# DLRM tower: embedding lookups, field-product layer and three-layer perceptron

A Trainium2 kernel in raw Bass, and a series of changes to it. Each change is traced through the code, then its result is given.

The kernel is hand-scheduled: every engine has its own instruction block, and printed semaphores order all traffic between them. Nine tables are gathered by indirect DMA, while the seven tables of `ONE_HOT` are cut into 64 chunks of 125 rows. For each chunk the vector engine writes a one-hot matrix into the ring `onehot`, the tensor engine multiplies it with `parts` into one of two PSUM banks, and `take_rows` reduces a finished table into `e_all`. This is done once per batch half: the first half runs before the main loop, the second is spread over its first steps by `late_lookups`. The main loop takes eight groups of 256 rows through spread, transpose, product with `x0`, contraction and the three layers.

## The inputs

The reference program's inputs, by name, type and shape:

~~~text
dense_ctx: float32 [2048, 16]
ids: int32 [2048, 16]
tbl_0: float32 [12500, 16]
tbl_1: float32 [1250, 16]
tbl_2: float32 [1000, 16]
tbl_3: float32 [1250, 16]
tbl_4: float32 [12500, 16]
tbl_5: float32 [125000, 16]
tbl_6: float32 [125000, 16]
tbl_7: float32 [125000, 16]
tbl_8: float32 [1250, 16]
tbl_9: float32 [1000, 16]
tbl_10: float32 [12500, 16]
tbl_11: float32 [1000, 16]
tbl_12: float32 [1250, 16]
tbl_13: float32 [12500, 16]
tbl_14: float32 [1250, 16]
tbl_15: float32 [1250, 16]
r_x0: float32 [2048, 39, 16]
W_top1: float32 [272, 512]
b_top1: float32 [512]
W_top2: float32 [512, 256]
b_top2: float32 [256]
W_top3: float32 [256, 1]
L0_rec_w: float32 [16, 16, 16]
L0_rec_alpha: float32 [624, 16]
L0_rec_hv: float32 [16, 16, 1]
~~~

## The kernel

This version passes the check below.

~~~python
from contextlib import ExitStack
import numpy as np
import concourse.bass as bass
from concourse import mybir
F32 = mybir.dt.float32
F32R = mybir.dt.float32r
F16 = mybir.dt.float16
BF16 = mybir.dt.bfloat16
I32 = mybir.dt.int32
ALU = mybir.AluOpType
ACT = mybir.ActivationFunctionType
AX_X = mybir.AxisListType.X
P = 128
VOCAB = [12500, 1250, 1000, 1250, 12500, 125000, 125000, 125000, 1250, 1000, 12500, 1000, 1250, 12500, 1250, 1250]
B, F, H, D, K = 2048, 39, 16, 16, 16
S = len(VOCAB)
E = S * D
REP = F
BLOCK = S * D
J = 8
ONE_HOT = [2, 9, 11, 1, 3, 8, 12]
GATHERED = [s for s in range(S) if s not in ONE_HOT]
RC = 125
CHUNKS = [VOCAB[s] // RC for s in ONE_HOT]
CHUNK0 = [sum(CHUNKS[:n]) for n in range(len(ONE_HOT))]
NCHUNK = sum(CHUNKS)
PARTS = 3
TILES = B // P
HALF = B // 2
HT = HALF // P
GB = 256
TPG = GB // P
SLOTS = 6
GROUPS = B // GB
HP = H // 2
F8 = -(-F // 8)
FM = 32
MC = J // 2
NC = MC + 1
EXW = MC * P + P
XLP = (NC + 1) // 2
N1, N2 = 512, 256
DC = 16
def first_value(f):
    return BLOCK * f // REP
def spread_runs():
    runs = []
    for lo, hi in ((0, FM), (FM, F)):
        for odd in (0, 1):
            fs = list(range(lo + odd, hi, 2))
            while fs:
                n = 1
                while n < len(fs) and first_value(fs[n]) == first_value(fs[0]) + 13 * n:
                    n += 1
                n -= n > 1 and first_value(fs[n - 1]) + J > E
                width = min(J, E - first_value(fs[0]))
                runs.append((fs[0], n, first_value(fs[0]), width))
                fs = fs[n:]
    return runs
RUNS = spread_runs()
NSMALL = len(ONE_HOT)
LOOKUPS = [(n, c) for n in range(NSMALL) for c in range(CHUNKS[n])]
LATE_STEPS = 12
def late_lookups(step):
    if not 0 <= step < LATE_STEPS:
        return range(0)
    return range(NCHUNK * step // LATE_STEPS, NCHUNK * (step + 1) // LATE_STEPS)
def shape_constants():
    e = np.arange(F * BLOCK).reshape(F, D, D)
    first = np.array([first_value(f) for f in range(F)])[:, None, None, None]
    slot = (e[:, :, None, :] // REP) == first + np.arange(J)[None, None, :, None]
    slot_mask = np.zeros((F8 * 8, D, P), np.float32)
    slot_mask[0:F] = slot.reshape(F, D, P)
    slot_mask = slot_mask.reshape(F8, P, P).transpose(1, 0, 2).reshape(P, F8 * P)
    slot_block = (np.arange(P)[:, None] // D == np.arange(J)[None]).astype(np.float32)
    rows = np.arange(P)
    half = np.stack([rows // FM % 2 == 0, rows // FM % 2 == 1, rows // 64 == 0, rows // 64 == 1], 1)
    table_row = np.concatenate([np.arange(P)[:, None] * c + np.arange(c) for c in CHUNKS], 1)
    return slot_mask, np.concatenate([slot_block, half, table_row], 1).astype(np.float32)
def dlrm_tower(nc, ids, ids_t, small_tables, tables, x0_g, dense_t, alpha, w_hv, w1z, w1d, w2, b2, w3,
               slot_mask, masks, y):
    with ExitStack() as ctx:
        def sb(name, shape, dt=F32):
            return ctx.enter_context(nc.sbuf_tensor(name, shape, dt))
        def sem(name):
            return ctx.enter_context(nc.semaphore(name))
        ident = sb("ident", [P, P])
        ids_sb = sb("ids_sb", [P, TILES, S], I32)
        e_all = sb("e_all", [P, TILES * E])
        spread = sb("spread", [P, 2, TPG, EXW])
        xl = sb("xl", [P, 2, NC, GB])
        x0_main = sb("x0_main", [P, 2, HP, GB])
        x0_last = sb("x0_last", [P, 2, HP, GB])
        prod = sb("prod", [P, NC, HP, GB])
        coef = sb("coef", [P, NC, HP, 2 * K])
        z_sb = sb("z_sb", [P, 2, 2, GB])
        h1_sb = sb("h1_sb", [P, N1 // P, GB])
        h2_sb = sb("h2_sb", [P, N2 // P, GB])
        y_sb = sb("y_sb", [P, GROUPS, GB // 4])
        dense_sb = sb("dense_sb", [P, B], F32R)
        w1z_sb = sb("w1z_sb", [P, 2, N1])
        w1d_sb = sb("w1d_sb", [P, N1], F32R)
        w2_sb = sb("w2_sb", [P, N1 // P, N2])
        b2_sb = sb("b2_sb", [P, N2 // P])
        w3_sb = sb("w3_sb", [P, N2 // P])
        masks_sb = sb("masks_sb", [P, J + 4 + NCHUNK])
        block_sb, half_sb, row_sb = masks_sb[:, 0:J], masks_sb[:, J:J + 4], masks_sb[0:RC, J + 4:J + 4 + NCHUNK]
        parts = sb("parts", [RC, NCHUNK, PARTS, D], BF16)
        ids_h = sb("ids_h", [RC, NSMALL, B], F16)
        onehot = sb("onehot", [RC, SLOTS, HALF], BF16)
        alpha_sb = sb("alpha_sb", [P, F8, K])
        w_hv_sb = sb("w_hv_sb", [P, K * H + K])
        wh_sb = sb("wh_sb", [P, K, H])
        bsum_sb = sb("bsum_sb", [P, F + 1, K])
        arena = prod[:, :, :, :].rearrange("p c h b -> p (c h b)")
        at = [0]
        def early(n):
            at[0] += n
            assert at[0] <= NC * HP * GB
            return arena[:, at[0] - n:at[0]]
        mask_sb = early(F8 * P)
        alpha_block = early(F8 * 8 * K).rearrange("p (c f k) -> p c f k", c=F8, f=8)
        wblock = early(K * J * H).rearrange("p (k j h) -> p k j h", k=K, j=J)
        blast = early(K * 2 * 8 * J).rearrange("p (k h f j) -> p k h f j", k=K, h=2, j=J)
        table_sb = early(NCHUNK * D)[0:RC, :].rearrange("p (c d) -> p c d", d=D)
        rest_sb = early(NCHUNK * D)[0:RC, :].rearrange("p (c d) -> p c d", d=D)
        ids_i = early(2 * HALF)[0:RC, :].bitcast(I32).rearrange("p (a b) -> p a b", a=2)
        dense_f = [spread[:, a, :, :].rearrange("p t c -> p (t c)")[:, 0:HALF] for a in range(2)]
        w1d_f = z_sb[:, 0, :, :].rearrange("p a b -> p (a b)")
        bank = [ctx.enter_context(nc.psum_tensor(f"bank{i}", [P, 512], F32)) for i in range(8)]
        z_ps = bank[0:2]
        t_ps = bank[2:4]
        h1_ps = bank[4:6]
        h2_ps = h1_ps[1]
        y_ps = h1_ps[0]
        look_ps = bank[6:8]
        b_ps, c_ps, c4_ps = bank[0:2], bank[2], bank[3]
        prep_in = sem("prep_in")
        masks_in = sem("masks_in")
        coef_in = sem("coef_in")
        table_in = sem("table_in")
        mlp_in = sem("mlp_in")
        pads_done = sem("pads_done")
        dense_in = sem("dense_in")
        dense_zeroed = sem("dense_zeroed")
        dense_high = sem("dense_high")
        dense_low = sem("dense_low")
        ident_done = sem("ident_done")
        ids_in = sem("ids_in")
        staged = [sem(f"staged{i}") for i in range(2)]
        ids_ready = sem("ids_ready")
        wh_done = sem("wh_done")
        alpha_spread = sem("alpha_spread")
        bsum_done = sem("bsum_done")
        bsum_copied = sem("bsum_copied")
        lhs_done = sem("lhs_done")
        c_done = sem("c_done")
        coef_done = sem("coef_done")
        split_step = sem("split_step")
        onehot_ready = sem("onehot_ready")
        onehot_used = sem("onehot_used")
        looked_up = sem("looked_up")
        gathered = [sem(f"gathered{i}") for i in range(2)]
        x0_in = [sem(f"x0_in{i}") for i in range(2)]
        spread_ready = sem("spread_ready")
        transposed = sem("transposed")
        xl_ready = sem("xl_ready")
        product_ready = sem("product_ready")
        contracted = sem("contracted")
        z_ready = sem("z_ready")
        h1_summed = sem("h1_summed")
        h1_ready = sem("h1_ready")
        h2_summed = sem("h2_summed")
        h2_ready = sem("h2_ready")
        y_summed = sem("y_summed")
        y_ready = sem("y_ready")
        stored = sem("stored")
        PREP_LOADS, MLP_LOADS, X0_LOADS, DENSE_LOADS = 2, 4, 4, 12
        block = ctx.enter_context(nc.Block())
        @block.sync
        def _(sp):
            sp.dma_start(masks_sb[:, :], masks).then_inc(masks_in, 16)
            sp.dma_start(alpha_sb[:, :, :], alpha.rearrange("(c p) k -> p c k", p=P)).then_inc(prep_in, 16)
            sp.dma_start(mask_sb, slot_mask).then_inc(prep_in, 16)
            sp.dma_start(w_hv_sb[:, :], w_hv.unsqueeze(0).broadcast_to([J, D, K * H + K])).then_inc(coef_in, 16)
            sp.dma_start(table_sb, small_tables.rearrange("p (c d) -> p c d", d=D)).then_inc(table_in, 16)
            sp.wait_ge(dense_zeroed, 3)
            for q in range(4):
                rows = slice(32 * q, 32 * q + DC + 1)
                for a in range(2):
                    sp.dma_start(dense_f[a][rows, :], dense_t[:, a * HALF:(a + 1) * HALF]).then_inc(dense_in, 16)
                sp.dma_start(w1d_f[rows, :], w1d).then_inc(dense_in, 16)
            def load_x0(g, p):
                if g >= 2:
                    sp.wait_ge(product_ready, NC * (g - 1))
                mine = x0_g[g:g + 1]
                for j in range(2):
                    sp.dma_start(x0_main[64 * j:64 * j + 2 * FM, p, :, :],
                                 mine[0, :, 0:FM, :]).then_inc(x0_in[p], 16)
                for odd in range(2):
                    sp.dma_start(x0_last[64 * odd:64 * odd + 64, p, :, :],
                                 mine[0, odd, FM:FM + 8, :].unsqueeze(1).broadcast_to(
                                     [8, J, HP * GB])).then_inc(x0_in[p], 16)
            load_x0(0, 0)
            load_x0(1, 1)
            sp.dma_start(w1z_sb[:, :, :], w1z.rearrange("(a p) n -> p a n", p=P)).then_inc(mlp_in, 16)
            sp.dma_start(w2_sb[:, :, :], w2.rearrange("(a p) n -> p a n", p=P)).then_inc(mlp_in, 16)
            sp.dma_start(w3_sb[:, :], w3.rearrange("(a p) n -> p (a n)", p=P),
                         allow_slow_non_contiguous=True).then_inc(mlp_in, 16)
            for g in range(2, GROUPS):
                load_x0(g, g % 2)
            sp.wait_ge(y_ready, GROUPS)
            sp.dma_start(y.rearrange("(g q b) a -> q g (b a)", g=GROUPS, q=4), y_sb[0:97:32, :, :]).then_inc(stored, 16)
            sp.wait_ge(stored, 16)
        @block.gpsimd
        def _(pool):
            pool.dma_start(ids_sb[:, :, :], ids.rearrange("(t p) s -> p t s", p=P)).then_inc(ids_in, 16)
            pool.memset(ident[:, :], 0.0).then_inc(ident_done, 1)
            pool.wait_ge(ident_done, 1)
            pool.affine_select(out=ident[:, :], in_=ident[:, :], compare_op=ALU.not_equal, fill=1.0, base=0,
                               pattern=[[-1, P]], channel_multiplier=1).then_inc(ident_done, 1)
            pool.wait_ge(ids_in, 16)
            per_group = 16 * TPG * len(GATHERED)
            for g in range(GROUPS):
                if g >= 2:
                    pool.wait_ge(gathered[g % 2], per_group * (g // 2))
                for t in range(g * TPG, (g + 1) * TPG):
                    for s in GATHERED:
                        pool.indirect_dma_start(
                            out=e_all[:, t * E + s * D:t * E + (s + 1) * D], out_offset=None,
                            in_=tables[s], in_offset=bass.IndirectOffsetOnAxis(ap=ids_sb[:, t, s:s + 1], axis=0),
                        ).then_inc(gathered[g % 2], 16)
        @block.scalar
        def _(act):
            def stage_ids(i):
                n, a = i % NSMALL, i // NSMALL
                act.dma_start(ids_i[:, i % 2, :], ids_t[n:n + 1, a * HALF:(a + 1) * HALF].broadcast_to(
                    [RC, HALF])).then_inc(staged[i % 2], 16)
            def cast_ids(i):
                n, a = i % NSMALL, i // NSMALL
                act.wait_ge(staged[i % 2], 16 * (i // 2 + 1))
                act.activation(ids_h[:, n, a * HALF:(a + 1) * HALF], ids_i[:, i % 2, :], ACT.Copy).then_inc(ids_ready, 1)
                if i + 2 < 2 * NSMALL:
                    act.wait_ge(ids_ready, i + 1)
                    stage_ids(i + 2)
            stage_ids(0)
            stage_ids(1)
            act.dma_start(b2_sb[:, :], b2.rearrange("(a p) -> p a", p=P), allow_slow_non_contiguous=True).then_inc(mlp_in, 16)
            for i in range(NSMALL):
                cast_ids(i)
            act.wait_ge(dense_in, 16 * DENSE_LOADS)
            for a in range(2):
                act.activation(dense_sb[:, a * HALF:(a + 1) * HALF], dense_f[a], ACT.Copy).then_inc(dense_high, 1)
            act.activation(w1d_sb[:, :], w1d_f, ACT.Copy).then_inc(dense_high, 1)
            for i in range(NSMALL, 2 * NSMALL):
                cast_ids(i)
            def spread_group(g, p):
                act.wait_ge(gathered[p], 16 * TPG * len(GATHERED) * (g // 2 + 1))
                act.wait_ge(looked_up, NSMALL * (g // (GROUPS // 2) + 1))
                last = None
                for f0, count, i0, width in RUNS:
                    for odd in range(2):
                        src = window(g, i0, count, width)
                        if f0 < FM:
                            dst = spread[:, p, :, 0:MC * P].rearrange("p t (j h f) -> p t j h f", j=J, h=2)[
                                :, :, 0:width, odd, f0:f0 + 2 * count - 1:2]
                        else:
                            dst = spread[:, p, :, MC * P:EXW].rearrange("p t (h f j) -> p t h f j", h=2, f=8)[
                                :, :, odd, f0 - FM:f0 - FM + 2 * count - 1:2, 0:width].rearrange("p t f j -> p t j f")
                        last = act.activation(dst, src, ACT.Copy)
                last.then_inc(spread_ready, 1)
            def window(g, i0, count, width):
                first = e_all[:, g * TPG * E + i0:g * TPG * E + i0 + 1]
                return bass.AP(first.tensor, first.offset, [list(first.ap[0]), [E, TPG], [1, width], [13, count]])
            def copy_xl(g, p):
                for i in range(XLP):
                    act.wait_ge(transposed, XLP * g + (i + 1))
                    n = min(2, NC - 2 * i)
                    act.activation(xl[:, p, 2 * i:2 * i + n, :],
                                   t_ps[(p + i) % 2][:, 0:n * GB].rearrange("p (a b) -> p a b", a=n),
                                   ACT.Copy).then_inc(xl_ready, 1)
            def relu1(m):
                for i in range(2):
                    act.wait_ge(h1_summed, 2 * m + (i + 1))
                    act.activation(h1_sb[:, 2 * i:2 * i + 2, :],
                                   h1_ps[i][:, :].rearrange("p (a b) -> p a b", a=2), ACT.Relu).then_inc(h1_ready, 1)
            def relu2(m):
                act.wait_ge(h2_summed, m + 1)
                for a in range(2):
                    act.activation(h2_sb[:, a, :], h2_ps[:, a * GB:(a + 1) * GB], ACT.Relu,
                                   bias=b2_sb[:, a:a + 1]).then_inc(h2_ready, 1)
            def copy_y(m):
                act.wait_ge(y_summed, m + 1)
                act.activation(y_sb[:, m, :], y_ps[:, 0:GB // 4], ACT.Copy).then_inc(y_ready, 1)
            def copy_z(g, p):
                act.wait_ge(contracted, NC * (g + 1))
                act.activation(z_sb[:, p, :, :], z_ps[p][:, :].rearrange("p (a b) -> p a b", a=2),
                               ACT.Copy).then_inc(z_ready, 1)
            act.wait_ge(pads_done, 1)
            act.wait_ge(mlp_in, 16 * MLP_LOADS)
            spread_group(0, 0)
            copy_xl(0, 0)
            spread_group(1, 1)
            for g in range(GROUPS):
                p = g % 2
                if g < GROUPS - 1:
                    copy_xl(g + 1, 1 - p)
                if g > 0:
                    relu1(g - 1)
                if g < GROUPS - 2:
                    spread_group(g + 2, p)
                if g > 0:
                    relu2(g - 1)
                    copy_y(g - 1)
                copy_z(g, p)
            relu1(GROUPS - 1)
            relu2(GROUPS - 1)
            copy_y(GROUPS - 1)
        @block.vector
        def _(dve):
            for a in range(2):
                dve.memset(dense_f[a], 0.0).then_inc(dense_zeroed, 1)
            dve.memset(w1d_f, 0.0).then_inc(dense_zeroed, 1)
            def split_dense():
                dve.wait_ge(dense_high, 3)
                for a in range(2):
                    cols = slice(a * HALF, (a + 1) * HALF)
                    dve.tensor_tensor(dense_sb[64:P, cols], dense_f[a][64:P, :], dense_sb[64:P, cols],
                                      ALU.subtract).then_inc(dense_low, 1)
                for q in (32, 96):
                    dve.tensor_tensor(w1d_sb[q:q + 32, :], w1d_f[q:q + 32, :], w1d_sb[q:q + 32, :],
                                      ALU.subtract).then_inc(dense_low, 1)
                dve.wait_ge(dense_low, 4)
                pads = spread[:, :, :, MC * P:EXW].rearrange("p a t (h c) -> p (a t) h c", h=2)
                dve.memset(pads[:, :, :, (F - FM) * J - 1:64], 0.0).then_inc(pads_done, 1)
            def split_tables():
                dve.wait_ge(table_in, 16)
                dve.tensor_copy(parts[:, :, 0, :], table_sb).then_inc(split_step, 1)
                dve.wait_ge(split_step, 1)
                dve.tensor_tensor(rest_sb, table_sb, parts[:, :, 0, :], ALU.subtract).then_inc(split_step, 1)
                dve.wait_ge(split_step, 2)
                dve.tensor_copy(parts[:, :, 1, :], rest_sb).then_inc(split_step, 1)
                dve.wait_ge(split_step, 3)
                dve.tensor_tensor(parts[:, :, 2, :], rest_sb, parts[:, :, 1, :], ALU.subtract).then_inc(split_step, 1)
            def spread_alpha():
                dve.wait_ge(prep_in, 16 * PREP_LOADS)
                dve.tensor_tensor(alpha_block, alpha_sb[:, :, :].unsqueeze(2).broadcast_to([P, F8, 8, K]),
                                  block_sb.unsqueeze(1).unsqueeze(3).broadcast_to([P, F8, 8, K]),
                                  ALU.mult).then_inc(alpha_spread, 1)
            def coef_operands():
                dve.wait_ge(coef_in, 16)
                dve.tensor_tensor(wh_sb[:, :, :], w_hv_sb[:, 0:K * H].rearrange("p (k h) -> p k h", k=K),
                                  w_hv_sb[:, K * H:].unsqueeze(2).broadcast_to([P, K, H]), ALU.mult).then_inc(wh_done, 1)
                dve.wait_ge(wh_done, 1)
                dve.tensor_tensor(wblock, wh_sb[:, :, :].unsqueeze(2).broadcast_to([P, K, J, H]),
                                  block_sb.unsqueeze(1).unsqueeze(3).broadcast_to([P, K, J, H]),
                                  ALU.mult).then_inc(lhs_done, 1)
                dve.wait_ge(bsum_done, 1)
                dve.tensor_copy(bsum_sb[:, 0:FM, :],
                                b_ps[0][:, :].rearrange("p (f k) -> p f k", k=K)).then_inc(bsum_copied, 1)
                dve.tensor_copy(bsum_sb[:, FM:FM + 8, :],
                                b_ps[1][:, 0:8 * K].rearrange("p (f k) -> p f k", k=K)).then_inc(bsum_copied, 1)
                dve.wait_ge(bsum_copied, 2)
                for h in range(2):
                    dve.tensor_tensor(
                        blast[:, :, h, :, :], bsum_sb[:, FM:FM + 8, :].rearrange("p f k -> p k f").unsqueeze(3).broadcast_to([P, K, 8, J]),
                        block_sb.unsqueeze(1).unsqueeze(2).broadcast_to([P, K, 8, J]), ALU.mult).then_inc(lhs_done, 1)
            def copy_coef():
                dve.wait_ge(c_done, 1)
                for h in range(2):
                    dve.tensor_scalar(
                        coef[:, 0:MC, :, h * K:(h + 1) * K].rearrange("p c a k -> p (c a) k"),
                        c_ps[:, :].rearrange("p (k c) -> p c k", k=K), half_sb[:, h:h + 1], None,
                        ALU.mult).then_inc(coef_done, 1)
                    dve.tensor_scalar(
                        coef[:, MC, :, h * K:(h + 1) * K],
                        c4_ps[:, 0:K * H].rearrange("p (k a h) -> p h a k", k=K, h=2)[:, h], half_sb[:, 2 + h:3 + h], None,
                        ALU.mult).then_inc(coef_done, 1)
            def make_onehot(a, i):
                n, c = LOOKUPS[i]
                at = a * NCHUNK + i
                if at >= SLOTS:
                    dve.wait_ge(onehot_used, at - SLOTS + 1)
                if c == 0:
                    dve.wait_ge(ids_ready, a * NSMALL + n + 1)
                dve.tensor_scalar(onehot[:, at % SLOTS, :], ids_h[:, n, a * HALF:(a + 1) * HALF],
                                  row_sb[:, i:i + 1], None, ALU.is_equal).then_inc(onehot_ready, 1)
            def take_rows(a, n):
                dve.wait_ge(onehot_used, a * NCHUNK + CHUNK0[n] + CHUNKS[n])
                s = ONE_HOT[n]
                dve.tensor_reduce(
                    e_all[:, :].rearrange("p (t i) -> p t i", i=E)[:, a * HT:(a + 1) * HT, s * D:(s + 1) * D],
                    look_ps[(a * NSMALL + n) % 2][:, 0:HT * PARTS * D].rearrange("p (t c d) -> p t d c", t=HT, c=PARTS),
                    AX_X, ALU.add).then_inc(looked_up, 1)
            def lookup_step(a, i):
                make_onehot(a, i)
                n, c = LOOKUPS[i]
                if n > 0 and c == SLOTS:
                    take_rows(a, n - 1)
            dve.wait_ge(masks_in, 16)
            spread_alpha()
            coef_operands()
            split_tables()
            for i, (n, c) in enumerate(LOOKUPS):
                lookup_step(0, i)
                if (n, c) == (1, CHUNKS[1] - 1):
                    copy_coef()
                if (n, c) == (3, CHUNKS[3] - 1):
                    split_dense()
            take_rows(0, NSMALL - 1)
            for g in range(GROUPS):
                p = g % 2
                dve.wait_ge(x0_in[p], 16 * X0_LOADS * (g // 2 + 1))
                for c in range(NC):
                    dve.wait_ge(xl_ready, XLP * g + (c // 2 + 1))
                    if g > 0:
                        dve.wait_ge(contracted, NC * (g - 1) + (c + 1))
                    x0 = x0_main if c < MC else x0_last
                    dve.tensor_tensor(prod[:, c, :, :], x0[:, p, :, :],
                                      xl[:, p, c, :].unsqueeze(1).broadcast_to([P, HP, GB]),
                                      ALU.mult).then_inc(product_ready, 1)
                    for i in late_lookups(NC * g + c - 1):
                        lookup_step(1, i)
                    if NC * g + c == LATE_STEPS:
                        take_rows(1, NSMALL - 1)
        @block.tensor
        def _(pe):
            def sum_alpha():
                pe.wait_ge(prep_in, 16 * PREP_LOADS)
                pe.wait_ge(alpha_spread, 1)
                for c in range(F8):
                    last = pe.matmul(b_ps[c // 4][:, c % 4 * P:(c % 4 + 1) * P], mask_sb[:, c * P:(c + 1) * P],
                                     alpha_block[:, c, :, :].rearrange("p f k -> p (f k)"), start=True, stop=True)
                last.then_inc(bsum_done, 1)
            def make_coef(k):
                if k == 0:
                    pe.wait_ge(bsum_copied, 2)
                    pe.wait_ge(lhs_done, 3)
                for j in range(2):
                    for odd in range(2):
                        row = 64 * j + 32 * odd
                        pe.matmul(c_ps[row:row + FM, k * MC * HP:(k + 1) * MC * HP], bsum_sb[:, 0:FM, k],
                                  wblock[:, k, j::2, odd::2], start=True, stop=True)
                last = pe.matmul(c4_ps[:, k * H:(k + 1) * H], blast[:, k, :, :, :].rearrange("p h f j -> p (h f j)"),
                                 wh_sb[:, k, :], start=True, stop=True)
                if k == K - 1:
                    last.then_inc(c_done, 1)
            def look_up(a, i):
                n, c = LOOKUPS[i]
                at = a * NCHUNK + i
                turn = a * NSMALL + n
                if c == 0 and turn >= 2:
                    pe.wait_ge(looked_up, turn - 1)
                pe.wait_ge(onehot_ready, at + 1)
                for t in range(HT):
                    last = pe.matmul(look_ps[turn % 2][:, t * PARTS * D:(t + 1) * PARTS * D],
                                     onehot[:, at % SLOTS, t * P:(t + 1) * P],
                                     parts[:, i, :, :].rearrange("p c d -> p (c d)"),
                                     start=(c == 0 and t == 0), stop=(c == CHUNKS[n] - 1), skip_group_check=True)
                last.then_inc(onehot_used, 1)
            sum_alpha()
            for k in range(K):
                make_coef(k)
            pe.wait_ge(split_step, 4)
            for i in range(NCHUNK):
                look_up(0, i)
            def transpose_values(g, p):
                pe.wait_ge(spread_ready, g + 1)
                for i in range(XLP):
                    if g > 0 or i >= 2:
                        pe.wait_ge(xl_ready, XLP * g + (i - 1))
                    for c in range(2 * i, min(2 * i + 2, NC)):
                        for t in range(TPG):
                            col = c % 2 * GB + t * P
                            last = pe.transpose(t_ps[(p + i) % 2][:, col:col + P],
                                                spread[:, p, t, c * P:(c + 1) * P], ident[:, :])
                    last.then_inc(transposed, 1)
            def contract(g, p, c):
                pe.wait_ge(product_ready, NC * g + (c + 1))
                for a in range(2):
                    for q in range(4):
                        last = pe.matmul(z_ps[p][32 * q:32 * q + 32, a * GB:(a + 1) * GB], coef[:, c, 4 * a + q, :],
                                         prod[:, c, 4 * a + q, :], start=(c == 0 and a == 0), stop=(c == NC - 1),
                                         skip_group_check=True)
                last.then_inc(contracted, 1)
            def layer1(m, p, i):
                if m > 0 and i == 0:
                    pe.wait_ge(y_ready, m)
                for a in range(2):
                    out = h1_ps[i][:, a * GB:(a + 1) * GB]
                    cols = slice((2 * i + a) * P, (2 * i + a + 1) * P)
                    pe.matmul(out, w1d_sb[:, cols], dense_sb[:, m * GB:(m + 1) * GB], start=True, stop=False)
                    pe.matmul(out, w1z_sb[:, 0, cols], z_sb[:, p, 0, :], start=False, stop=False)
                    last = pe.matmul(out, w1z_sb[:, 1, cols], z_sb[:, p, 1, :], start=False, stop=True)
                last.then_inc(h1_summed, 1)
            def layer2(m):
                pe.wait_ge(h1_ready, 2 * m + 2)
                for a in range(2):
                    for c in range(N1 // P):
                        last = pe.matmul(h2_ps[:, a * GB:(a + 1) * GB], w2_sb[:, c, a * P:(a + 1) * P],
                                         h1_sb[:, c, :], start=(c == 0), stop=(c == N1 // P - 1))
                last.then_inc(h2_summed, 1)
            def layer3(m):
                pe.wait_ge(h2_ready, 2 * m + 2)
                for a in range(2):
                    for q in range(4):
                        last = pe.matmul(y_ps[32 * q:32 * q + 1, 0:GB // 4], w3_sb[:, a:a + 1],
                                         h2_sb[:, a, q * (GB // 4):(q + 1) * (GB // 4)], start=(a == 0), stop=(a == 1))
                last.then_inc(y_summed, 1)
            pe.wait_ge(ident_done, 2)
            pe.wait_ge(coef_done, 4)
            pe.wait_ge(mlp_in, 16 * (MLP_LOADS))
            pe.wait_ge(dense_low, 4)
            transpose_values(0, 0)
            for g in range(GROUPS):
                p = g % 2
                if g < GROUPS - 1:
                    transpose_values(g + 1, 1 - p)
                for c in range(NC):
                    contract(g, p, c)
                    if g > 0 and c == 0:
                        pe.wait_ge(z_ready, g)
                    if g > 0 and c < 2:
                        layer1(g - 1, 1 - p, c)
                    if g > 0 and c == 3:
                        layer2(g - 1)
                    for i in late_lookups(NC * g + c):
                        look_up(1, i)
                if g > 0:
                    layer3(g - 1)
            pe.wait_ge(z_ready, GROUPS)
            m, p = GROUPS - 1, (GROUPS - 1) % 2
            layer1(m, p, 0)
            layer1(m, p, 1)
            layer2(m)
            layer3(m)
def kernel(dense_ctx, ids, r_x0, W_top1, b_top1, W_top2, b_top2, W_top3, L0_rec_w, L0_rec_alpha, L0_rec_hv, **tables):
    import numpy as _np
    import concourse.bacc as _bacc
    from concourse import mybir as _mybir
    from concourse.bass_utils import run_bass_kernel_spmd as _run
    flat = lambda a: _np.ascontiguousarray(_np.asarray(a))
    ids, w1, hv = flat(ids), flat(W_top1), flat(L0_rec_hv)
    slot_mask, masks = shape_constants()
    x0 = _np.zeros((B, FM + 8, H), _np.float32)
    x0[:, 0:F] = flat(r_x0)
    arrays = {
        "ids": ids,
        "ids_t": flat(ids[:, ONE_HOT].T),
        **{f"tbl_{s}": flat(tables[f"tbl_{s}"]) for s in GATHERED},
        "x0_g": flat(x0.reshape(GROUPS, GB, FM + 8, HP, 2).transpose(0, 4, 2, 3, 1).reshape(GROUPS, 2, FM + 8, HP * GB)),
        "small_tables": _np.concatenate([flat(tables[f"tbl_{s}"]).reshape(RC, -1) for s in ONE_HOT], 1),
        "dense_t": _np.concatenate([flat(dense_ctx).T, _np.ones((1, B), _np.float32)], 0),
        "alpha": _np.concatenate([flat(L0_rec_alpha), _np.zeros(((8 * F8 - F) * S, K), _np.float32)], 0),
        "w_hv": _np.concatenate([flat(L0_rec_w).transpose(2, 0, 1).reshape(D, K * H), hv[:, :, 0].T], 1),
        "w1z": flat(w1[:K * H].reshape(K, H, N1).transpose(1, 0, 2).reshape(K * H, N1)),
        "w1d": _np.concatenate([w1[K * H:], flat(b_top1)[None]], 0),
        "w2": flat(W_top2),
        "b2": flat(b_top2),
        "w3": flat(W_top3),
        "slot_mask": slot_mask,
        "masks": masks,
    }
    nc = _bacc.Bacc("TRN2", target_bir_lowering=False, num_devices=1)
    aps = {n: nc.dram_tensor(n, a.shape, _mybir.dt.from_np(a.dtype), kind="ExternalInput").ap() for n, a in arrays.items()}
    table_aps = {s: aps.pop(f"tbl_{s}") for s in GATHERED}
    y = nc.dram_tensor("y", (B, 1), _mybir.dt.float32, kind="ExternalOutput").ap()
    dlrm_tower(nc, tables=table_aps, y=y, **aps)
    return _run(nc, [arrays], core_ids=[0]).results[0]["y"]
~~~

## The check

Each version is built for the chip and then run in the instruction-level simulator with its race detector on. The run must end, and the outputs must be finite and agree with the reference within bounds. A version can fail by a data race (a PSUM bank conflict among them), a semaphore race, a deadlock, NaN or inf, wrong values, a read of memory that it has not written, or a refusal by the build. The simulator fills memory that was never written with NaN and refuses most reads of bytes that still belong to an earlier tile.

## Change 1, to the kernel above

~~~diff
--- before.py
+++ after.py
@@ -30,7 +30,7 @@
 HT = HALF // P
 GB = 256
 TPG = GB // P
-SLOTS = 6
+SLOTS = 8
 GROUPS = B // GB
 HP = H // 2
 F8 = -(-F // 8)
@@ -395,7 +395,7 @@
             def lookup_step(a, i):
                 make_onehot(a, i)
                 n, c = LOOKUPS[i]
-                if n > 0 and c == SLOTS:
+                if n > 0 and c == 5:
                     take_rows(a, n - 1)
             dve.wait_ge(masks_in, 16)
             spread_alpha()
@@ -419,8 +419,9 @@
                     dve.tensor_tensor(prod[:, c, :, :], x0[:, p, :, :],
                                       xl[:, p, c, :].unsqueeze(1).broadcast_to([P, HP, GB]),
                                       ALU.mult).then_inc(product_ready, 1)
-                    for i in late_lookups(NC * g + c - 1):
-                        lookup_step(1, i)
+                    if NC * g + c > 0:
+                        for i in late_lookups(NC * g + c - 1):
+                            lookup_step(1, i)
                     if NC * g + c == LATE_STEPS:
                         take_rows(1, NSMALL - 1)
         @block.tensor
~~~

The change enlarges the `onehot` ring from six slots to eight, has `lookup_step` call `take_rows` at chunk 5 instead of chunk `SLOTS`, and skips the late lookups at the first product. Two things are to be checked: whether the vector engine and `look_up` issue the same second-half lookups in the same order, and whether every `onehot_used` count that `take_rows` awaits can be reached at chunk 5.

`late_lookups` returns `range(0)` outside steps 0 to 11, and steps 0 to 11 walk lookups 0 to 63 once. The vector engine passes `NC * g + c - 1`; at product 0 that is step -1, which is empty, so `if NC * g + c > 0:` skips nothing that ran. The tensor engine passes `NC * g + c`, again steps 0 to 11. Both index by `at = a * NCHUNK + i`, so slots and `onehot_ready` counts agree. The vector engine makes step s after product s + 1, so the contraction in front of those lookups has its product.

`CHUNKS` is 8, 8, 8, 10, 10, 10, 10, so every table has a chunk 5. There `take_rows(a, n - 1)` awaits `CHUNK0[n]` lookups of the half, `CHUNK0[n] + 6` one-hots exist, and the slot wait was `CHUNK0[n] - 2`, which covers lookup `CHUNK0[n] - 3`, the slot's last reader. Table n - 1 starts on the tensor engine once table n - 3 is taken, which happens at chunk 5 of table n - 2. Each awaited count can therefore be reached, and each half takes seven tables.

Verdict: it passes the check.

Result: the version passed the check.

## Change 2, to the kernel above

~~~diff
--- before.py
+++ after.py
@@ -30,7 +30,7 @@
 HT = HALF // P
 GB = 256
 TPG = GB // P
-SLOTS = 6
+SLOTS = 7
 GROUPS = B // GB
 HP = H // 2
 F8 = -(-F // 8)
@@ -395,7 +395,7 @@
             def lookup_step(a, i):
                 make_onehot(a, i)
                 n, c = LOOKUPS[i]
-                if n > 0 and c == SLOTS:
+                if n > 0 and c == 6:
                     take_rows(a, n - 1)
             dve.wait_ge(masks_in, 16)
             spread_alpha()
~~~

The change gives `onehot` seven slots instead of six and has `lookup_step` call `take_rows` at the literal chunk 6 rather than at chunk `SLOTS`. Two things are to be checked: whether the `onehot_used` wait in `make_onehot` keeps each of the seven slots until its matmuls have read it, and whether `take_rows` runs once per table in time for the `looked_up` waits in `look_up`.

With seven slots `make_onehot` awaits `onehot_used` of `at - SLOTS + 1`, which is `at - 6`. `look_up` increments it on the last of its eight matmuls, and the Trainium skill's TensorE page states that matmuls complete in program order. A count of `at - 6` therefore means that lookup `at - 7`, the previous reader of slot `at % 7`, has finished. The wait for `onehot_ready` of `at + 1` orders each read after its write.

`CHUNKS` is 8, 8, 8, 10, 10, 10, 10, so chunk 6 comes once in each table. Tables 1 to 6 take their predecessor there, and one more call per half takes table 6: seven takes. At lookup 14, table 1 chunk 6, both the slot wait and `take_rows(0, 0)` ask for 8, and turns 0 and 1 need no `looked_up`. From turn 2 on, `look_up` awaits `turn - 1`, whose last take is that of turn - 2. It was issued at chunk 6 of the preceding table, or after the first half's loop, before any one-hot of this turn. No wait closes a circle.

Verdict: it passes the check.

Result: the version passed the check.

## Change 3, to the kernel above

~~~diff
--- before.py
+++ after.py
@@ -30,7 +30,7 @@
 HT = HALF // P
 GB = 256
 TPG = GB // P
-SLOTS = 6
+SLOTS = 8
 GROUPS = B // GB
 HP = H // 2
 F8 = -(-F // 8)
~~~

The change raises `SLOTS` from 6 to 8, which sets both the number of `onehot` slots and the chunk at which `lookup_step` calls `take_rows`. Two things are to be checked: whether each slot of `onehot` is rewritten only after `onehot_used` covers its last reader, and whether `take_rows` is called for every table so that `looked_up` reaches each count awaited in `look_up`.

With eight slots `make_onehot` awaits `at - 7`, which means lookup `at - 8` has incremented `onehot_used` on its last matmul. That lookup is the slot's last reader, so no slot is rewritten early.

`lookup_step` calls `take_rows` only when `c == SLOTS`, now 8. `CHUNKS` is 8, 8, 8, 10, 10, 10, 10, so tables 1 and 2 end at chunk 7 and never call it. The first call stands at table 3, chunk 8, which is lookup 32. The tensor engine finishes lookups 0 to 15, leaving `onehot_used` at 16. Lookup 16 opens turn 2 and awaits `looked_up` of 1, which is still 0. The vector engine fills the eight slots with lookups 16 to 23, and at lookup 24 awaits `onehot_used` of 24 - 8 + 1 = 17.

Only lookup 16 can supply the 17th increment, and only a `take_rows` beyond lookup 24 can release lookup 16. The rows of tables 0 and 1 would also never be taken, but the circle closes at lookup 24, before that could show in any value.

Verdict: it deadlocks.

Result: the version deadlocked.

~~~text
DeadlockException: Deadlock detected!
simulate(): machine quiescent with 5 timeline(s) still parked — deadlock:
  Core 0: DVE waits for PE, PE waits for DVE.
  Core 0: DVE is stuck at I-979 (EventSemaphore, just before kernel.py:386): onehot_used (Sem124) is 16 and must be >= 17. PE I-1592 (Matmult, kernel.py:456) would add 1, but comes 8 instructions after I-1584, where PE is stuck; 111 more instructions would add to it.
  Core 0: PE is stuck at I-1584 (EventSemaphore, just before kernel.py:456): looked_up (Sem125) is 0 and must be >= 1. DVE I-998 (TensorReduce, kernel.py:391) would add 1, but comes 10 instructions after I-979, where DVE is stuck; 9 more instructions would add to it.
[cut]
~~~

## Change 4, to the kernel above

~~~diff
--- before.py
+++ after.py
@@ -30,7 +30,7 @@
 HT = HALF // P
 GB = 256
 TPG = GB // P
-SLOTS = 6
+SLOTS = 9
 GROUPS = B // GB
 HP = H // 2
 F8 = -(-F // 8)
~~~

The change raises `SLOTS` from 6 to 9, which sets both the number of `onehot` slots and the chunk at which `lookup_step` calls `take_rows`. Two things are to be checked: whether every table has its `take_rows` call before `look_up` awaits the matching `looked_up` count, and whether the nine-slot `onehot` fits in SBUF beside the other buffers.

`lookup_step` calls `take_rows` when `c == SLOTS`, now 9. `CHUNKS` is 8, 8, 8, 10, 10, 10, 10, so only tables 3 to 6 have a chunk 9, and the first call stands at lookup 24 + 9 = 33. The tensor engine completes lookups 0 to 15, which bring `onehot_used` to 16. Lookup 16 is chunk 0 of turn 2 and awaits `looked_up` of `turn - 1` = 1, while the count is 0.

The vector engine runs on: lookup 24 awaits 24 - 9 + 1 = 16 and passes, then lookup 25 awaits 17. The 17th increment comes from lookup 16 alone, which stands behind `looked_up`. The first increment of `looked_up` stands behind lookup 25 on the vector engine. Neither engine can move.

The memory is not at fault. Nine slots take 9 × 1,024 × 2 = 18,432 bytes per partition, and the printed buffers sum to 206,528. The Trainium skill's SBUF page gives about 208 KiB usable, 212,992 bytes. The kernel fits and stops on the semaphores.

Verdict: it deadlocks.

Result: the version deadlocked.

~~~text
DeadlockException: Deadlock detected!
simulate(): machine quiescent with 17 timeline(s) still parked — deadlock:
  core 0 I-1001: parked on DeviceAcquire { device: Engine { engine: DVE, component: WAIT_STAGE }, role: OTHER, parts: DeviceParts { mask: 65535, mode: 0 } }
  core 0 I-1002: parked on DeviceAcquire { device: Engine { engine: DVE, component: WAIT_STAGE }, role: OTHER, parts: DeviceParts { mask: 65535, mode: 0 } }
  core 0 I-1003: parked on DeviceAcquire { device: Engine { engine: DVE, component: ISSUE_QUEUE }, role: OTHER, parts: DeviceParts { mask: 65535, mode: 0 } }
  core 0 I-1583: parked on SemWait { wait: SyncWait { sync_type: semaphore, id: 125, ant_name: Some("looked_up"), wait_mode: sem_ge_imm, wait_value: Some(1), wait_reg: None }, receive_overhead_ns: 12 }
[cut]
~~~

## Change 5, on top of change 2

~~~diff
--- before.py
+++ after.py
@@ -179,6 +179,7 @@
         block = ctx.enter_context(nc.Block())
         @block.sync
         def _(sp):
+            sp.dma_start(table_sb, small_tables.rearrange("p (c d) -> p c d", d=D)).then_inc(table_in, 16)
             sp.dma_start(masks_sb[:, :], masks).then_inc(masks_in, 16)
             sp.dma_start(alpha_sb[:, :, :], alpha.rearrange("(c p) k -> p c k", p=P)).then_inc(prep_in, 16)
             sp.dma_start(mask_sb, slot_mask).then_inc(prep_in, 16)
@@ -395,7 +396,7 @@
             def lookup_step(a, i):
                 make_onehot(a, i)
                 n, c = LOOKUPS[i]
-                if n > 0 and c == 6:
+                if n > 0 and c == 5:
                     take_rows(a, n - 1)
             dve.wait_ge(masks_in, 16)
             spread_alpha()
~~~

The change adds a load of `small_tables` into `table_sb` at the head of the sync queue, beside the existing one, and moves the `take_rows` call from chunk 6 to chunk 5. Two things are to be checked: whether `take_rows` at chunk 5 awaits an `onehot_used` count that can be reached, and whether the `table_in` wait in `split_tables` covers every write to `table_sb`.

At chunk 5 of table n the slot wait with seven slots is `CHUNK0[n] - 1`, and `take_rows` awaits `CHUNK0[n]` with `CHUNK0[n] + 6` one-hots of the half made. Table n - 1 needs only the take of table n - 3, issued at chunk 5 of table n - 2. That count can be reached.

The sync queue now writes `table_sb` twice, as its first and sixth load: 125 partitions of 4,096 bytes each time. Four loads stand between them, and no wait on `table_in`. The Trainium skill's DMA page says that on one queue an earlier transfer need not have finished writing when a later one does; only the completion semaphore orders them. The two writes therefore race.

`dve.wait_ge(table_in, 16)` is a second fault, since both loads add 32. By the same page 125 partitions use 5 engines, so each load adds 11 at issue and 22 can stand before data lands. The write pair is met first: the read follows `coef_in`, signalled by the fifth load. Both writes carry equal bytes, yet nothing orders them, and a data race alone fails the check.

Verdict: it fails with a data race.

Result: the version failed with a data race.

~~~text
RaceCondition: Single-core race (core 0)
WRITE(prod) without proper synchronization with prior op WRITE(prod) that updates table_in to 16, but this WRITE only waited on table_in >= 0. Both are SDMA packets (numbered per (queue, engine) ring, over the whole run, in the order their producers registered them): prior is packets on HWDGE queue of SP (qSPDynamicHW) engines 0,1,2,3,4 (#0 on engine 0); current is packets on HWDGE queue of SP (qSPDynamicHW) engines 0,1,2,3,4 (#5 on engine 0): same ring (engine 0), but no packet from #0 up to (not including) #5 carries DMB or WB, and a bit on the later packet itself orders nothing before it. R [cut]
[cut]
~~~

## Change 6, on top of change 2

~~~diff
--- before.py
+++ after.py
@@ -60,11 +60,19 @@
 RUNS = spread_runs()
 NSMALL = len(ONE_HOT)
 LOOKUPS = [(n, c) for n in range(NSMALL) for c in range(CHUNKS[n])]
-LATE_STEPS = 12
+SPLIT_FIRST = CHUNK0[3]
+TAKE_AT = 5
+SUM_AT, OPERANDS_AT, BLAST_AT, COEF_AT = 7, 10, 14, 17
+DENSE_AT = 45
+LATE_FIRST = 14
+LATE_STEPS = 11
 def late_lookups(step):
-    if not 0 <= step < LATE_STEPS:
+    if step < 0:
+        return range(LATE_FIRST)
+    if step >= LATE_STEPS:
         return range(0)
-    return range(NCHUNK * step // LATE_STEPS, NCHUNK * (step + 1) // LATE_STEPS)
+    return range(LATE_FIRST + (NCHUNK - LATE_FIRST) * step // LATE_STEPS,
+                 LATE_FIRST + (NCHUNK - LATE_FIRST) * (step + 1) // LATE_STEPS)
 def shape_constants():
     e = np.arange(F * BLOCK).reshape(F, D, D)
     first = np.array([first_value(f) for f in range(F)])[:, None, None, None]
@@ -395,7 +403,7 @@
             def lookup_step(a, i):
                 make_onehot(a, i)
                 n, c = LOOKUPS[i]
-                if n > 0 and c == 6:
+                if n > 0 and c == 5:
                     take_rows(a, n - 1)
             dve.wait_ge(masks_in, 16)
             spread_alpha()
~~~

The change adds scheduling constants, makes `late_lookups` return the first 14 lookups for negative steps and spread the rest over 11 steps, and moves `take_rows` to chunk 5. Two things are to be checked: whether the vector and tensor engines draw the same second-half lookups from `late_lookups`, and whether `take_rows(1, NSMALL - 1)` at `LATE_STEPS` follows the last `make_onehot` it depends on.

`late_lookups` now returns `range(LATE_FIRST)`, lookups 0 to 13, for a negative step. The vector engine calls it with `NC * g + c - 1`, which is -1 at product 0, so it starts on second-half lookups 0 to 13. The tensor engine calls it with `NC * g + c`, never below 0, and step 0 gives it lookups 14 to 17. No line of the tensor engine issues `look_up(1, i)` for i below 14.

The first half leaves `onehot_used` at 64. With `SLOTS` 7 the vector engine makes lookups 0 to 6, `at` 64 to 70, awaiting 58 to 64. That brings `onehot_ready` to 71. Lookup 7 has `at` 71 and awaits 65. After the first contraction the tensor engine stands at lookup 14, which awaits `onehot_ready` of 64 + 14 + 1 = 79. Its matmuls would give the 65th increment, and the vector engine must pass lookup 7 to reach 79.

`take_rows(1, NSMALL - 1)` stands at product 11, after step 10 with lookups 59 to 63, so its place is in order. Neither engine gets there.

Verdict: it deadlocks.

Result: the version deadlocked.

~~~text
DeadlockException: Deadlock detected!
simulate(): machine quiescent with 44 timeline(s) still parked — deadlock:
  core 0 I-1103: parked on SemWait { wait: SyncWait { sync_type: semaphore, id: 124, ant_name: Some("onehot_used"), wait_mode: sem_ge_imm, wait_value: Some(65), wait_reg: None }, receive_overhead_ns: 7 }
  core 0 I-1105: parked on DeviceAcquire { device: Engine { engine: DVE, component: WAIT_STAGE }, role: OTHER, parts: DeviceParts { mask: 65535, mode: 0 } }
  core 0 I-2069: parked on DeviceAcquire { device: Engine { engine: PE, component: WAIT_STAGE }, role: OTHER, parts: DeviceParts { mask: 65535, mode: 0 } }
  core 0 I-2069: parked on SemWait { wait: SyncWait { sync_type: semaphore, id: 123, ant_name: Some("onehot_ready"), wait_mode: sem_ge_imm, wait_value: Some(79), wait_reg: None }, receive_overhead_ns: 29 }
[cut]
~~~
